# A change to a kernel

A Trainium2 kernel in Tile for eight cores. Each change is traced through the code before it is run; then its result is given, and at the end why.

## The inputs

From the reference program:

~~~python
kernel_name = 'mk_xattn_ffn_d1_seqx_r4_17b2b6'
~~~

The reference program's inputs, by name, type and shape, before any split over the cores:

~~~text
x: bfloat16 [1, 2048, 256]
ctx_1024: bfloat16 [1, 1601, 256]
L0_xattn_w1: bfloat16 [256, 1024]
L0_xattn_b1: bfloat16 [1024]
L0_xattn_w2: bfloat16 [1024, 256]
L0_xattn_b2: bfloat16 [256]
L0_xattn_g1: bfloat16 [256]
L0_xattn_beta1: bfloat16 [256]
L0_xattn_g2: bfloat16 [256]
L0_xattn_beta2: bfloat16 [256]
L0_xattn_g3: bfloat16 [256]
L0_xattn_beta3: bfloat16 [256]
L0_ffn_wg: bfloat16 [8, 256]
L0_ffn_w1: bfloat16 [8, 512, 256]
L0_ffn_w3: bfloat16 [8, 512, 256]
L0_ffn_w2: bfloat16 [8, 256, 512]
~~~

## The kernel

This version passes the check below.

~~~python
import numpy as np
import ml_dtypes
import concourse.bass as bass
import concourse.tile as tile
from concourse import mybir
BF = mybir.dt.bfloat16
F32 = mybir.dt.float32
ACTF = mybir.ActivationFunctionType
ALU = mybir.AluOpType
AX = mybir.AxisListType
EPS = 1e-5
NEG = -30000.0
def input_shard_spec():
    return {}
def kernel(tc: tile.TileContext, ins: dict, outs: list) -> None:
    nc = tc.nc
    out = outs[0]
    x = ins["x"][0, :, :]
    ctx = ins["ctx_1024"][0, :, :]
    P = 128
    D = 256
    NK = 16
    NC = 13
    NTANH = 4
    pp = np.arange(128)[None, :, None]
    qq = 8 * np.arange(16)[None, None, :] + np.arange(8)[:, None, None]
    diag_np = np.where(pp <= qq, 0.0, NEG).astype(ml_dtypes.bfloat16)
    diag_d = nc.inline_tensor(diag_np, name="diagmask")
    identf_d = nc.inline_tensor(np.eye(128).astype(np.float32), name="identity32")
    ident_d = nc.inline_tensor(np.eye(128).astype(ml_dtypes.bfloat16), name="identity")
    pid_s = nc.sync.partition_id()
    pid_g = nc.gpsimd.partition_id()
    from contextlib import ExitStack
    es = ExitStack()
    with es:
        const = es.enter_context(tc.tile_pool(name="const", bufs=1))
        work = es.enter_context(tc.tile_pool(name="work", bufs=3))
        small = es.enter_context(tc.tile_pool(name="small", bufs=6))
        psS = es.enter_context(tc.tile_pool(name="psS", bufs=6, space=bass.MemoryType.PSUM))
        psO = es.enter_context(tc.tile_pool(name="psO", bufs=1, space=bass.MemoryType.PSUM))
        psT = es.enter_context(tc.tile_pool(name="psT", bufs=1, space=bass.MemoryType.PSUM))
        nc.scalar.preload_act_table_set("natural_log_exp_and_others")
        ident = const.tile([P, P], BF, name="ident")
        nc.gpsimd.dma_start(out=ident[:], in_=ident_d[:, :])
        dmask = const.tile([P, 16], BF, name="dmask")
        nc.gpsimd.dma_start(out=dmask[:], in_=diag_d[bass.ds(pid_g, 1), :, :].rearrange("c p i -> p (c i)"))
        xq = const.tile([P, 2, D], BF, name="xq")
        nc.sync.dma_start(
            out=xq[:],
            in_=x.rearrange("(t p c) d -> p t c d", c=8, p=P)[:, :, bass.ds(pid_s, 1), :].rearrange("p t c d -> p t (c d)"),
        )
        xk = const.tile([P, NK, D], BF, name="xk")
        for g in range(4):
            nc.sync.dma_start(out=xk[:, 4 * g:4 * g + 4, :], in_=x[512 * g:512 * g + 512, :].rearrange("(j p) d -> p j d", p=P))
        vecs = const.tile([16, P], BF, name="vecs")
        for r, nme, n in ((0, "L0_xattn_g1", 2), (2, "L0_xattn_beta1", 2), (4, "L0_xattn_g2", 2), (6, "L0_xattn_beta2", 2), (8, "L0_xattn_b1", 8)):
            nc.sync.dma_start(out=vecs[r:r + n, :], in_=ins[nme][:].rearrange("(r p) -> r p", p=P))
        wgn = const.tile([8, D], BF, name="wgn")
        nc.sync.dma_start(out=wgn[:], in_=ins["L0_ffn_wg"][:, :])
        identf = const.tile([P, P], F32, name="identf")
        nc.sync.dma_start(out=identf[:], in_=identf_d[:, :])
        rows = {}
        for nme in ("L0_xattn_g1", "L0_xattn_beta1", "L0_xattn_g2", "L0_xattn_beta2", "L0_xattn_b2", "L0_xattn_g3", "L0_xattn_beta3"):
            tt = const.tile([P, D], BF, name="row_" + nme[9:])
            nc.sync.dma_start(out=tt[:], in_=ins[nme][:][None, :].to_broadcast([P, D]))
            rows[nme[9:]] = tt
        ones = const.tile([P, 512], BF, name="ones")
        nc.vector.memset(ones[:], 1.0)
        epst = const.tile([P, 1], F32, name="epst")
        nc.vector.memset(epst[:], EPS)
        mhalf = const.tile([P, 1], F32, name="mhalf")
        nc.vector.memset(mhalf[:], -0.5)
        warm = psO.tile([P, 512], F32, name="o")
        for i in range(14):
            nc.tensor.matmul(warm[:], lhsT=ones[:, 0:P], rhs=ones[:], start=True, stop=True)
        mask = const.tile([P, 9 * P], BF, name="mask")
        nc.gpsimd.memset(mask[:, 0:1024], 0.0)
        for jj in range(1, 8):
            nc.gpsimd.memset(mask[:, 128 * jj:128 * jj + 16 * jj], NEG)
        nc.gpsimd.tensor_copy(
            out=mask[:].rearrange("p (a b) -> p a b", b=144)[:, :, 0:16],
            in_=dmask[:, None, :].to_broadcast([P, 8, 16]),
        )
        yv = const.tile([P, NK, D + 2], BF, name="yv")
        nc.vector.memset(yv[:, :, D:D + 1], 1.0)
        cv = const.tile([P, NC, D + 2], BF, name="cv")
        nc.vector.memset(cv[:, :, D:D + 1], 1.0)
        def stats(src, n):
            mv = small.tile([P, n, 2], F32, name="mv%d" % n)
            for j in range(n):
                st = small.tile([P, 6], F32, name="bst")
                nc.vector.bn_stats(out=st[:], in_=src(j))
                nc.vector.bn_aggr(out=mv[:, j, :], in_=st[:])
            rstd = small.tile([P, n, 1], F32, name="rstd%d" % n)
            nc.scalar.activation(rstd[:], mv[:, :, 1:2], ACTF.Ln, bias=epst[:])
            nc.scalar.activation(rstd[:], rstd[:], ACTF.Exp, scale=-0.5)
            return mv, rstd
        def normalize(dst, src, mv, rstd, j):
            nc.vector.tensor_scalar(out=dst, in0=src, scalar1=mv[:, j, 0:1], scalar2=rstd[:, j, :], op0=ALU.subtract, op1=ALU.mult)
        yf = const.tile([P, 2, D], F32, name="yf")
        yq = const.tile([P, 2, D], BF, name="yq")
        dl = const.tile([P, 2, D], BF, name="dl")
        sd = const.tile([P, 2, 1], F32, name="sd")
        junk = const.tile([P, D], BF, name="junk")
        yqT = const.tile([P, 2, 2, P], BF, name="yqT")
        def query(t):
            mv, rs = stats(lambda j: xq[:, t, :], 1)
            normalize(yq[:, t, :], xq[:, t, :], mv, rs, 0)
            pq = psT.tile([P, 2, P], BF, name="pst")
            for k in range(2):
                nc.tensor.transpose(pq[:, k, :], yq[:, t, k * P:(k + 1) * P], ident[:])
            nc.vector.tensor_scalar_mul(yqT[:, t, :, :], pq[:], 1.0 / 16.0)
            return mv, rs
        def query_low(t, mv, rs):
            nc.gpsimd.tensor_scalar(out=yf[:, t, :], in0=xq[:, t, :], scalar1=mv[:, 0, 0:1], scalar2=rs[:, 0, :], op0=ALU.subtract, op1=ALU.mult)
            nc.gpsimd.tensor_sub(dl[:, t, :], yf[:, t, :], yq[:, t, :])
            nc.scalar.activation(junk[:], yq[:, t, :], ACTF.Square, scale=0.25, accum_out=sd[:, t, :])
        yT = const.tile([P, NK, 2, P], BF, name="yT")
        def keys(g):
            mv, rs = stats(lambda j: xk[:, 4 * g + j, :], 4)
            nb = small.tile([P, 4, 1], F32, name="nb")
            nc.vector.scalar_tensor_tensor(out=nb[:], in0=mv[:, :, 0:1], scalar=-1.0, in1=rs[:], op0=ALU.mult, op1=ALU.mult)
            for j in range(4):
                dst = yv[:, 4 * g + j, 0:D]
                src = xk[:, 4 * g + j, :]
                if j == 1:
                    nc.gpsimd.tensor_scalar(out=dst, in0=src, scalar1=rs[:, j, :], scalar2=nb[:, j, :], op0=ALU.mult, op1=ALU.add)
                elif j == 3 and g < 2:
                    normalize(dst, src, mv, rs, j)
                elif j == 3:
                    nc.gpsimd.tensor_scalar(out=dst, in0=src, scalar1=rs[:, j, :], scalar2=nb[:, j, :], op0=ALU.mult, op1=ALU.add)
                else:
                    nc.scalar.activation(dst, src, ACTF.Identity, bias=nb[:, j, :], scale=rs[:, j, :])
            for h in range(2):
                pt = psS.tile([P, 2, 2, P], BF, name="s")
                for j in range(2):
                    for k in range(2):
                        nc.tensor.transpose(pt[:, j, k, :], yv[:, 4 * g + 2 * h + j, k * P:(k + 1) * P], ident[:])
                dst = yT[:, 4 * g + 2 * h:4 * g + 2 * h + 2, :, :]
                if h == 1:
                    nc.scalar.copy(dst, pt[:])
                else:
                    nc.vector.tensor_copy(dst, pt[:])
            return rs
        ct = const.tile([P, 2, 1664], BF, name="ct")
        nc.sync.dma_start_transpose(out=ct[:, :, 0:800], in_=ctx[0:800, :])
        nc.sync.dma_start_transpose(out=ct[:, :, 800:1600], in_=ctx[800:1600, :])
        nc.sync.dma_start(out=cv[:, 0:12, 0:D], in_=ctx[0:1536, :].rearrange("(j p) d -> p j d", p=P))
        nc.sync.dma_start(out=cv[0:65, 12, 0:D], in_=ctx[1536:1601, :])
        wf1 = const.tile([P, 2, 1024], BF, name="wf1")
        nc.sync.dma_start(out=wf1[:], in_=ins["L0_xattn_w1"][:, :].rearrange("(k p) f -> p k f", p=P))
        wf2 = const.tile([P, 8, D], BF, name="wf2")
        nc.sync.dma_start(out=wf2[:], in_=ins["L0_xattn_w2"][:, :].rearrange("(k p) d -> p k d", p=P))
        w1t = const.tile([P, 8, 2, 512], BF, name="w1t")
        w3t = const.tile([P, 8, 2, 512], BF, name="w3t")
        w2t = const.tile([P, 8, 4, 256], BF, name="w2t")
        for e in range(8):
            nc.sync.dma_start_transpose(out=w1t[:, e, :, :], in_=ins["L0_ffn_w1"][e, :, :])
            nc.sync.dma_start_transpose(out=w3t[:, e, :, :], in_=ins["L0_ffn_w3"][e, :, :])
            nc.sync.dma_start_transpose(out=w2t[:, e, :, :], in_=ins["L0_ffn_w2"][e, :, :])
        ctail = const.tile([P, 2, 65], BF, name="ctail")
        def ctx_tail():
            pc = psT.tile([P, 2, 66], BF, name="pst")
            for k in range(2):
                nc.tensor.transpose(pc[:, k, 0:65], cv[0:65, 12, k * P:(k + 1) * P], ident[0:65, 0:65])
            nc.vector.tensor_copy(ctail[:], pc[:, :, 0:65])
        class Att:
            def __init__(self, qT, kT, vals, tiles, masked, own=None):
                self.qT, self.kT, self.vals, self.tiles, self.masked, self.own = qT, kT, vals, tiles, masked, own
                self.banks = [tiles[i:i + 4] for i in range(0, len(tiles), 4)]
                self.S = []
                self.run = None
            def scores(self):
                for bk in self.banks:
                    s = psS.tile([P, 4, P], F32, name="s")
                    self.S.append(s)
                    first = True
                    jj0 = self.masked(bk[0][0])
                    if jj0 is not None:
                        nc.tensor.matmul(s[:].rearrange("p a b -> p (a b)"), lhsT=ident[:], rhs=mask[:, 128 * jj0:128 * jj0 + 512], start=True, stop=False)
                        first = False
                    for i, (j, w) in enumerate(bk):
                        jj = self.masked(j)
                        lo = 0 if jj is None else 16 * jj
                        for k in range(2):
                            nc.tensor.matmul(s[0:w, i, lo:P], lhsT=self.kT(j, k), rhs=self.qT(k)[:, lo:P], start=first, stop=(i == len(bk) - 1 and k == 1))
                            first = False
                    w0 = bk[0][1]
                    n = len(bk)
                    mx = work.tile([P, P], BF, name="mx")
                    if w0 < P:
                        run = self.run
                        nc.vector.tensor_max(run[0:w0, :], s[0:w0, 0, :], run[0:w0, :])
                        continue
                    nc.vector.tensor_reduce(out=mx[:], in_=s[:, 0:n, :].rearrange("p k q -> p q k"), axis=AX.X, op=ALU.max)
                    if self.run is None:
                        self.run = mx
                    else:
                        r2 = work.tile([P, P], BF, name="run")
                        nc.vector.tensor_max(r2[:], self.run[:], mx[:])
                        self.run = r2
            def maxes(self):
                pm = psT.tile([P, P], BF, name="pst")
                nc.tensor.transpose(pm[:], self.run[:], ident[:])
                nm = small.tile([P, 1], F32, name="nm")
                nc.vector.tensor_reduce(out=nm[:], in_=pm[:], axis=AX.X, op=ALU.max, negate=True)
                dg = work.tile([P, P], BF, name="dg")
                nc.vector.tensor_scalar_mul(dg[:], ident[:], nm[:])
                if self.own is not None:
                    nmb = small.tile([P, 1], BF, name="nmb")
                    pd = small.tile([P, 1], F32, name="pd")
                    nc.scalar.activation(pd[:], self.own[0], ACTF.Exp, bias=nm[:])
                    dp = work.tile([P, P], BF, name="dp")
                    nc.vector.tensor_scalar_mul(dp[:], ident[:], pd[:])
                self.p = []
                for b, bk in enumerate(self.banks):
                    w0 = bk[0][1]
                    n = len(bk)
                    s = self.S[b]
                    nc.tensor.matmul(s[0:w0, 0:n, :], lhsT=ones[:, 0:w0], rhs=dg[:, None, :].to_broadcast([P, n, P]), start=False, stop=True, skip_group_check=True)
                    p = work.tile([P, 4, P], BF, name="p", bufs=9)
                    nc.scalar.activation(p[0:w0, 0:n, :], s[0:w0, 0:n, :], ACTF.Exp)
                    self.p.append(p)
                O = psO.tile([P, D + 1], F32, name="o")
                idx = 0
                last = len(self.tiles) - 1
                for b, bk in enumerate(self.banks):
                    for i, (j, w) in enumerate(bk):
                        nc.tensor.matmul(O[:], lhsT=self.p[b][0:w, i, :], rhs=self.vals(j)[0:w, 0:D + 1], start=(idx == 0), stop=(idx == last))
                        if idx == 0 and self.own is not None:
                            nc.tensor.matmul(O[:, 0:D], lhsT=dp[:], rhs=self.own[1], start=False, stop=False, skip_group_check=True)
                        idx += 1
                return O
        def residual(O, res):
            ri = small.tile([P, 1], F32, name="ri")
            nc.vector.reciprocal(ri[:], O[:, D:D + 1])
            r = work.tile([P, D], F32, name="r")
            nc.vector.scalar_tensor_tensor(out=r[:], in0=O[:, 0:D], scalar=ri[:], in1=res, op0=ALU.mult, op1=ALU.add)
            return r
        def lnorm(r, name, pool=True):
            if pool:
                st = small.tile([P, 6], F32, name="bst")
                nc.vector.bn_stats(out=st[:], in_=r[:])
                mv = small.tile([P, 1, 2], F32, name="mvp")
                nc.vector.bn_aggr(out=mv[:, 0, :], in_=st[:])
                ve = small.tile([P, 1], F32, name="ve")
                nc.vector.tensor_scalar_add(ve[:], mv[:, 0, 1:2], EPS)
                rs = small.tile([P, 1, 1], F32, name="rsp")
                nc.gpsimd.tensor_tensor(out=rs[:, 0, :], in0=ve[:], in1=mhalf[:], op=ALU.pow)
            else:
                mv, rs = stats(lambda j: r[:], 1)
            n = work.tile([P, D], F32, name=name)
            normalize(n[:], r[:], mv, rs, 0)
            return n
        def transposed(n, dst, scale, bias):
            pt = psT.tile([P, 2, P], F32, name="pst")
            for k in range(2):
                nc.tensor.transpose(pt[:, k, :], n[:, k * P:(k + 1) * P], identf[:])
            for k in range(2):
                if scale is None:
                    nc.vector.tensor_copy(dst[:, k, :], pt[:, k, :])
                else:
                    nc.vector.tensor_scalar(out=dst[:, k, :], in0=pt[:, k, :], scalar1=scale(k), scalar2=bias(k), op0=ALU.mult, op1=ALU.add)
        def self_att(t):
            if t == 0:
                tl = [(j, P) for j in range(8)]
                mk = lambda j: j
            else:
                tl = [(j, P) for j in range(16)]
                mk = lambda j: j - 8 if j >= 8 else None
            return Att(lambda k: yqT[:, t, k, :], lambda j, k: yT[:, j, k, :], lambda j: yv[:, j, :], tl, mk, own=(sd[:, t, :], dl[:, t, :]))
        def ln1(t, O):
            r = residual(O, yf[:, t, :])
            n1 = lnorm(r, "n1")
            dst = work.tile([P, 2, P], BF, name="q2T")
            transposed(n1, dst, lambda k: g16[:, 0, k:k + 1], lambda k: g16[:, 1, k:k + 1])
            y1 = work.tile([P, D], F32, name="y1")
            nc.gpsimd.tensor_mul(y1[:], n1[:], rows["g1"][:])
            nc.gpsimd.tensor_add(y1[:], y1[:], rows["beta1"][:])
            return dst, y1
        y2T = const.tile([P, 2, 2, P], BF, name="y2T")
        ctl = [(j, P) for j in range(12)] + [(12, 65)]
        def cross_att(q2T):
            return Att(
                lambda k: q2T[:, k, :],
                lambda j, k: ct[:, k, j * P:(j + 1) * P] if j < 12 else ctail[:, k, :],
                lambda j: cv[:, j, :], ctl, lambda j: None)
        def ln2(t, O, y1):
            r = residual(O, y1[:])
            n2 = lnorm(r, "n2")
            transposed(n2, y2T[:, :, t, :], lambda k: cols[:, 4 + k:5 + k], lambda k: cols[:, 6 + k:7 + k])
            y2 = work.tile([P, D], F32, name="y2")
            nc.gpsimd.tensor_mul(y2[:], n2[:], rows["g2"][:])
            nc.gpsimd.tensor_add(y2[:], y2[:], rows["beta2"][:])
            nc.gpsimd.tensor_add(y2[:], y2[:], rows["b2"][:])
            return y2
        hT = const.tile([P, 2, 8, P], BF, name="hT")
        x1 = const.tile([P, 2, D], F32, name="x1")
        xb = const.tile([P, 2, D], F32, name="xb")
        xnTf = const.tile([P, 2, 2, P], F32, name="xnTf")
        xnT = const.tile([P, 2, 2, P], BF, name="xnT")
        we = const.tile([P, 2, 8], F32, name="we")
        def ffn(t, y2):
            for h in range(2):
                ph = psS.tile([P, 4, P], F32, name="s")
                for i in range(4):
                    f = 4 * h + i
                    for k in range(2):
                        nc.tensor.matmul(ph[:, i, :], lhsT=wf1[:, k, f * P:(f + 1) * P], rhs=y2T[:, k, t, :], start=(i == 0 and k == 0), stop=(i == 3 and k == 1))
                for i in range(4):
                    f = 4 * h + i
                    if i % 2 == 0:
                        nc.scalar.activation(hT[:, t, f, :], ph[:, i, :], ACTF.Relu, bias=cols[:, 8 + f:9 + f])
                    else:
                        nc.vector.tensor_scalar(out=hT[:, t, f, :], in0=ph[:, i, :], scalar1=cols[:, 8 + f:9 + f], scalar2=0.0, op0=ALU.add, op1=ALU.max)
            F = psO.tile([P, D + 1], F32, name="o")
            for f in range(8):
                nc.tensor.matmul(F[:, 0:D], lhsT=hT[:, t, f, :], rhs=wf2[:, f, :], start=(f == 0), stop=(f == 7))
            r = work.tile([P, D], F32, name="r")
            nc.vector.tensor_add(r[:], F[:, 0:D], y2[:])
            return r
        def ln34(t, r):
            nc.gpsimd.tensor_add(xb[:, t, :], xq[:, t, :], rows["beta3"][:])
            n3 = lnorm(r, "n3", True)
            t3 = work.tile([P, D], F32, name="t3")
            nc.vector.tensor_mul(t3[:], n3[:], rows["g3"][:])
            nc.vector.tensor_add(x1[:, t, :], t3[:], xb[:, t, :])
            n4 = lnorm(x1[:, t, :], "n4", True)
            pt = psT.tile([P, 2, P], F32, name="pst")
            for k in range(2):
                nc.tensor.transpose(pt[:, k, :], n4[:, k * P:(k + 1) * P], identf[:])
            nc.vector.tensor_copy(xnT[:, t, :, :], pt[:])
            nc.scalar.copy(xnTf[:, t, :, :], pt[:])
        mine = const.tile([P, 2, D], BF, name="mine")
        every = [const.tile([P, 8, D], BF, name="every%d" % t) for t in range(2)]
        ov = out[0, :, :].rearrange("(t p c) d -> p t c d", c=8, p=P)
        def router(t):
            pl = psT.tile([P, 8], F32, name="pst")
            for k in range(2):
                nc.tensor.matmul(pl[:], lhsT=xnTf[:, t, k, :], rhs=wgT[:, k, :], start=(k == 0), stop=(k == 1))
            lg = small.tile([P, 8], F32, name="lg")
            nc.vector.tensor_copy(lg[:], pl[:])
            mx8 = small.tile([P, 8], F32, name="mx8")
            nc.vector.max(mx8[:], lg[:])
            df = small.tile([P, 1], F32, name="df")
            nc.vector.tensor_sub(df[:], mx8[:, 0:1], mx8[:, 1:2])
            th = small.tile([P, 1], F32, name="th")
            nc.scalar.activation(th[:], df[:], ACTF.Tanh, scale=0.5)
            w2 = small.tile([P, 1], F32, name="w2")
            nc.vector.tensor_scalar(out=w2[:], in0=th[:], scalar1=-0.5, scalar2=0.5, op0=ALU.mult, op1=ALU.add)
            wa = small.tile([P, 8], F32, name="wa")
            nc.vector.tensor_scalar(out=wa[:], in0=lg[:], scalar1=mx8[:, 1:2], scalar2=w2[:], op0=ALU.is_ge, op1=ALU.mult)
            wb = small.tile([P, 8], F32, name="wb")
            nc.vector.tensor_scalar(out=wb[:], in0=lg[:], scalar1=mx8[:, 0:1], scalar2=th[:], op0=ALU.is_ge, op1=ALU.mult)
            nc.vector.tensor_add(we[:, t, :], wa[:], wb[:])
            if t == 0:
                nc.vector.tensor_scalar_mul(we[:, 0, 0:NTANH], we[:, 0, 0:NTANH], 0.5)
        def up(t, e):
            p1 = psS.tile([P, 4, P], F32, name="s")
            p3 = psS.tile([P, 4, P], F32, name="s")
            for pp_, wt in ((p1, w1t), (p3, w3t)):
                for i in range(4):
                    for k in range(2):
                        nc.tensor.matmul(pp_[:, i, :], lhsT=wt[:, e, k, i * P:(i + 1) * P], rhs=xnT[:, t, k, :], start=(i == 0 and k == 0), stop=(i == 3 and k == 1))
            gT = work.tile([P, 4, P], BF, name="gT")
            gf = gT[:].rearrange("p a b -> p (a b)")
            p1f = p1[:].rearrange("p a b -> p (a b)")
            p3f = p3[:].rearrange("p a b -> p (a b)")
            if t == 0 and e < NTANH:
                th = work.tile([P, 4 * P], F32, name="thf")
                nc.scalar.activation(th[:], p1f, ACTF.Tanh, scale=0.5)
                u = work.tile([P, 4 * P], F32, name="u")
                nc.vector.scalar_tensor_tensor(out=u[:], in0=th[:], scalar=1.0, in1=p1f, op0=ALU.add, op1=ALU.mult)
                nc.vector.tensor_mul(gf, u[:], p3f)
            else:
                s1 = work.tile([P, 4 * P], BF, name="s1")
                nc.scalar.activation(s1[:], p1f, ACTF.Silu)
                nc.vector.tensor_mul(gf, p3f, s1[:])
            return gT
        def down(t, e, gT):
            py = psS.tile([P, 512], F32, name="s")
            for i in range(4):
                nc.tensor.matmul(py[:, 0:D], lhsT=gT[:, i, :], rhs=w2t[:, e, i, :], start=(i == 0), stop=(i == 3))
            last = e == 7
            nc.vector.scalar_tensor_tensor(out=mine[:, t, :] if last else x1[:, t, :], in0=py[:, 0:D], scalar=we[:, t, e:e + 1], in1=x1[:, t, :], op0=ALU.mult, op1=ALU.add)
        def send(t):
            with tc.collective(replica_groups=[list(range(8))], shared_outs=[every[t][:]], sems=1) as cc:
                (recv,) = cc.sems
                cc.remote_dma_broadcast_einops(every[t][:], mine[:, t, :], remote_sem=recv, repeat="R p f -> S p R f")
                cc.wait_inc(recv, 16, acquire=[every[t][:]])
            nc.sync.dma_start(out=ov[:, t, :, :], in_=every[t][:])
        mv0, rs0 = query(0)
        keys(0)
        rl = keys(1)
        a0 = self_att(0)
        a0.scores()
        query_low(0, mv0, rs0)
        O = a0.maxes()
        pv = psT.tile([P, 16], BF, name="pst")
        nc.tensor.transpose(pv[:], vecs[:], ident[0:16, 0:16])
        cols = const.tile([P, 16], F32, name="cols")
        nc.vector.tensor_copy(cols[:], pv[:, 0:16])
        g16 = const.tile([P, 2, 2], F32, name="g16")
        nc.vector.tensor_scalar_mul(g16[:].rearrange("p a b -> p (a b)"), cols[:, 0:4], 1.0 / 16.0)
        wgT = const.tile([P, 2, 8], F32, name="wgT")
        pw = psT.tile([P, 2, 8], BF, name="pst")
        for k in range(2):
            nc.tensor.transpose(pw[:, k, :], wgn[:, k * P:(k + 1) * P], ident[0:8, 0:8])
        nc.vector.tensor_copy(wgT[:], pw[:])
        q20, y10 = ln1(0, O)
        ctx_tail()
        c0 = cross_att(q20)
        c0.scores()
        O = c0.maxes()
        y20 = ln2(0, O, y10)
        ln34(0, ffn(0, y20))
        mv1, rs1 = query(1)
        keys(2)
        rl = keys(3)
        tht = small.tile([P, 1], F32, name="tht")
        nc.scalar.activation(tht[:], rl[:, 0, :], ACTF.Tanh)
        a1 = self_att(1)
        a1.scores()
        query_low(1, mv1, rs1)
        O = a1.maxes()
        q21, y11 = ln1(1, O)
        c1 = cross_att(q21)
        c1.scores()
        O = c1.maxes()
        y21 = ln2(1, O, y11)
        ln34(1, ffn(1, y21))
        pend = None
        for t in range(2):
            for e in range(8):
                gT = up(t, e)
                if e == 0:
                    router(t)
                if pend is not None:
                    down(*pend)
                    if pend[1] == 7:
                        send(pend[0])
                pend = (t, e, gT)
        down(*pend)
        send(1)
~~~

## The check

Each version is built for the chip and then run in the instruction-level simulator with its race detector on. The run must end, and the outputs must be finite and agree with the reference within bounds. A version can fail by a data race, a semaphore race, a deadlock, NaN or inf, wrong values, a read of memory that it has not written, or a refusal by the build. The simulator fills memory that was never written with NaN and refuses most reads of bytes that still belong to an earlier tile. Tile gives a tile its slot at its first write; tiles of one tag take their slots in the order in which the code first writes them, while other ready work may be reordered; a deadlock over slots is found when the kernel is built.

## Change 1, to the kernel above

~~~diff
--- before.py
+++ after.py
@@ -21,7 +21,6 @@
     D = 256
     NK = 16
     NC = 13
-    NTANH = 4
     pp = np.arange(128)[None, :, None]
     qq = 8 * np.arange(16)[None, None, :] + np.arange(8)[:, None, None]
     diag_np = np.where(pp <= qq, 0.0, NEG).astype(ml_dtypes.bfloat16)
@@ -36,8 +35,8 @@
         const = es.enter_context(tc.tile_pool(name="const", bufs=1))
         work = es.enter_context(tc.tile_pool(name="work", bufs=3))
         small = es.enter_context(tc.tile_pool(name="small", bufs=6))
-        psS = es.enter_context(tc.tile_pool(name="psS", bufs=6, space=bass.MemoryType.PSUM))
-        psO = es.enter_context(tc.tile_pool(name="psO", bufs=1, space=bass.MemoryType.PSUM))
+        psS = es.enter_context(tc.tile_pool(name="psS", bufs=5, space=bass.MemoryType.PSUM))
+        psO = es.enter_context(tc.tile_pool(name="psO", bufs=2, space=bass.MemoryType.PSUM))
         psT = es.enter_context(tc.tile_pool(name="psT", bufs=1, space=bass.MemoryType.PSUM))
         nc.scalar.preload_act_table_set("natural_log_exp_and_others")
         ident = const.tile([P, P], BF, name="ident")
@@ -85,13 +84,19 @@
         nc.vector.memset(yv[:, :, D:D + 1], 1.0)
         cv = const.tile([P, NC, D + 2], BF, name="cv")
         nc.vector.memset(cv[:, :, D:D + 1], 1.0)
+        count = [0]
+        class Unique:
+            def tile(self, shape, dtype, name):
+                count[0] += 1
+                return const.tile(shape, dtype, name="%s_%d" % (name, count[0]))
+        one = Unique()
         def stats(src, n):
-            mv = small.tile([P, n, 2], F32, name="mv%d" % n)
+            mv = one.tile([P, n, 2], F32, name="mv%d" % n)
             for j in range(n):
-                st = small.tile([P, 6], F32, name="bst")
+                st = one.tile([P, 6], F32, name="bst")
                 nc.vector.bn_stats(out=st[:], in_=src(j))
                 nc.vector.bn_aggr(out=mv[:, j, :], in_=st[:])
-            rstd = small.tile([P, n, 1], F32, name="rstd%d" % n)
+            rstd = one.tile([P, n, 1], F32, name="rstd%d" % n)
             nc.scalar.activation(rstd[:], mv[:, :, 1:2], ACTF.Ln, bias=epst[:])
             nc.scalar.activation(rstd[:], rstd[:], ACTF.Exp, scale=-0.5)
             return mv, rstd
@@ -118,7 +123,7 @@
         yT = const.tile([P, NK, 2, P], BF, name="yT")
         def keys(g):
             mv, rs = stats(lambda j: xk[:, 4 * g + j, :], 4)
-            nb = small.tile([P, 4, 1], F32, name="nb")
+            nb = one.tile([P, 4, 1], F32, name="nb")
             nc.vector.scalar_tensor_tensor(out=nb[:], in0=mv[:, :, 0:1], scalar=-1.0, in1=rs[:], op0=ALU.mult, op1=ALU.mult)
             for j in range(4):
                 dst = yv[:, 4 * g + j, 0:D]
@@ -187,30 +192,29 @@
                             first = False
                     w0 = bk[0][1]
                     n = len(bk)
-                    mx = work.tile([P, P], BF, name="mx")
                     if w0 < P:
                         run = self.run
                         nc.vector.tensor_max(run[0:w0, :], s[0:w0, 0, :], run[0:w0, :])
                         continue
+                    mx = one.tile([P, P], BF, name="mx")
                     nc.vector.tensor_reduce(out=mx[:], in_=s[:, 0:n, :].rearrange("p k q -> p q k"), axis=AX.X, op=ALU.max)
                     if self.run is None:
                         self.run = mx
                     else:
-                        r2 = work.tile([P, P], BF, name="run")
+                        r2 = one.tile([P, P], BF, name="run")
                         nc.vector.tensor_max(r2[:], self.run[:], mx[:])
                         self.run = r2
             def maxes(self):
                 pm = psT.tile([P, P], BF, name="pst")
                 nc.tensor.transpose(pm[:], self.run[:], ident[:])
-                nm = small.tile([P, 1], F32, name="nm")
+                nm = one.tile([P, 1], F32, name="nm")
                 nc.vector.tensor_reduce(out=nm[:], in_=pm[:], axis=AX.X, op=ALU.max, negate=True)
-                dg = work.tile([P, P], BF, name="dg")
+                dg = one.tile([P, P], BF, name="dg")
                 nc.vector.tensor_scalar_mul(dg[:], ident[:], nm[:])
                 if self.own is not None:
-                    nmb = small.tile([P, 1], BF, name="nmb")
-                    pd = small.tile([P, 1], F32, name="pd")
+                    pd = one.tile([P, 1], F32, name="pd")
                     nc.scalar.activation(pd[:], self.own[0], ACTF.Exp, bias=nm[:])
-                    dp = work.tile([P, P], BF, name="dp")
+                    dp = one.tile([P, P], BF, name="dp")
                     nc.vector.tensor_scalar_mul(dp[:], ident[:], pd[:])
                 self.p = []
                 for b, bk in enumerate(self.banks):
@@ -218,38 +222,38 @@
                     n = len(bk)
                     s = self.S[b]
                     nc.tensor.matmul(s[0:w0, 0:n, :], lhsT=ones[:, 0:w0], rhs=dg[:, None, :].to_broadcast([P, n, P]), start=False, stop=True, skip_group_check=True)
-                    p = work.tile([P, 4, P], BF, name="p", bufs=9)
+                    p = one.tile([P, 4, P], BF, name="p")
                     nc.scalar.activation(p[0:w0, 0:n, :], s[0:w0, 0:n, :], ACTF.Exp)
                     self.p.append(p)
-                O = psO.tile([P, D + 1], F32, name="o")
+                O = psO.tile([P, 512], F32, name="o")
                 idx = 0
                 last = len(self.tiles) - 1
                 for b, bk in enumerate(self.banks):
                     for i, (j, w) in enumerate(bk):
-                        nc.tensor.matmul(O[:], lhsT=self.p[b][0:w, i, :], rhs=self.vals(j)[0:w, 0:D + 1], start=(idx == 0), stop=(idx == last))
+                        nc.tensor.matmul(O[:, 0:D + 1], lhsT=self.p[b][0:w, i, :], rhs=self.vals(j)[0:w, 0:D + 1], start=(idx == 0), stop=(idx == last))
                         if idx == 0 and self.own is not None:
                             nc.tensor.matmul(O[:, 0:D], lhsT=dp[:], rhs=self.own[1], start=False, stop=False, skip_group_check=True)
                         idx += 1
                 return O
         def residual(O, res):
-            ri = small.tile([P, 1], F32, name="ri")
+            ri = one.tile([P, 1], F32, name="ri")
             nc.vector.reciprocal(ri[:], O[:, D:D + 1])
-            r = work.tile([P, D], F32, name="r")
+            r = one.tile([P, D], F32, name="r")
             nc.vector.scalar_tensor_tensor(out=r[:], in0=O[:, 0:D], scalar=ri[:], in1=res, op0=ALU.mult, op1=ALU.add)
             return r
         def lnorm(r, name, pool=True):
             if pool:
-                st = small.tile([P, 6], F32, name="bst")
+                st = one.tile([P, 6], F32, name="bst")
                 nc.vector.bn_stats(out=st[:], in_=r[:])
-                mv = small.tile([P, 1, 2], F32, name="mvp")
+                mv = one.tile([P, 1, 2], F32, name="mvp")
                 nc.vector.bn_aggr(out=mv[:, 0, :], in_=st[:])
-                ve = small.tile([P, 1], F32, name="ve")
+                ve = one.tile([P, 1], F32, name="ve")
                 nc.vector.tensor_scalar_add(ve[:], mv[:, 0, 1:2], EPS)
-                rs = small.tile([P, 1, 1], F32, name="rsp")
+                rs = one.tile([P, 1, 1], F32, name="rsp")
                 nc.gpsimd.tensor_tensor(out=rs[:, 0, :], in0=ve[:], in1=mhalf[:], op=ALU.pow)
             else:
                 mv, rs = stats(lambda j: r[:], 1)
-            n = work.tile([P, D], F32, name=name)
+            n = one.tile([P, D], F32, name=name)
             normalize(n[:], r[:], mv, rs, 0)
             return n
         def transposed(n, dst, scale, bias):
@@ -272,9 +276,9 @@
         def ln1(t, O):
             r = residual(O, yf[:, t, :])
             n1 = lnorm(r, "n1")
-            dst = work.tile([P, 2, P], BF, name="q2T")
+            dst = one.tile([P, 2, P], BF, name="q2T")
             transposed(n1, dst, lambda k: g16[:, 0, k:k + 1], lambda k: g16[:, 1, k:k + 1])
-            y1 = work.tile([P, D], F32, name="y1")
+            y1 = one.tile([P, D], F32, name="y1")
             nc.gpsimd.tensor_mul(y1[:], n1[:], rows["g1"][:])
             nc.gpsimd.tensor_add(y1[:], y1[:], rows["beta1"][:])
             return dst, y1
@@ -289,7 +293,7 @@
             r = residual(O, y1[:])
             n2 = lnorm(r, "n2")
             transposed(n2, y2T[:, :, t, :], lambda k: cols[:, 4 + k:5 + k], lambda k: cols[:, 6 + k:7 + k])
-            y2 = work.tile([P, D], F32, name="y2")
+            y2 = one.tile([P, D], F32, name="y2")
             nc.gpsimd.tensor_mul(y2[:], n2[:], rows["g2"][:])
             nc.gpsimd.tensor_add(y2[:], y2[:], rows["beta2"][:])
             nc.gpsimd.tensor_add(y2[:], y2[:], rows["b2"][:])
@@ -302,7 +306,7 @@
         we = const.tile([P, 2, 8], F32, name="we")
         def ffn(t, y2):
             for h in range(2):
-                ph = psS.tile([P, 4, P], F32, name="s")
+                ph = psO.tile([P, 4, P], F32, name="o")
                 for i in range(4):
                     f = 4 * h + i
                     for k in range(2):
@@ -313,16 +317,16 @@
                         nc.scalar.activation(hT[:, t, f, :], ph[:, i, :], ACTF.Relu, bias=cols[:, 8 + f:9 + f])
                     else:
                         nc.vector.tensor_scalar(out=hT[:, t, f, :], in0=ph[:, i, :], scalar1=cols[:, 8 + f:9 + f], scalar2=0.0, op0=ALU.add, op1=ALU.max)
-            F = psO.tile([P, D + 1], F32, name="o")
+            F = psO.tile([P, 512], F32, name="o")
             for f in range(8):
                 nc.tensor.matmul(F[:, 0:D], lhsT=hT[:, t, f, :], rhs=wf2[:, f, :], start=(f == 0), stop=(f == 7))
-            r = work.tile([P, D], F32, name="r")
+            r = one.tile([P, D], F32, name="r")
             nc.vector.tensor_add(r[:], F[:, 0:D], y2[:])
             return r
         def ln34(t, r):
             nc.gpsimd.tensor_add(xb[:, t, :], xq[:, t, :], rows["beta3"][:])
             n3 = lnorm(r, "n3", True)
-            t3 = work.tile([P, D], F32, name="t3")
+            t3 = one.tile([P, D], F32, name="t3")
             nc.vector.tensor_mul(t3[:], n3[:], rows["g3"][:])
             nc.vector.tensor_add(x1[:, t, :], t3[:], xb[:, t, :])
             n4 = lnorm(x1[:, t, :], "n4", True)
@@ -338,23 +342,21 @@
             pl = psT.tile([P, 8], F32, name="pst")
             for k in range(2):
                 nc.tensor.matmul(pl[:], lhsT=xnTf[:, t, k, :], rhs=wgT[:, k, :], start=(k == 0), stop=(k == 1))
-            lg = small.tile([P, 8], F32, name="lg")
+            lg = one.tile([P, 8], F32, name="lg")
             nc.vector.tensor_copy(lg[:], pl[:])
-            mx8 = small.tile([P, 8], F32, name="mx8")
+            mx8 = one.tile([P, 8], F32, name="mx8")
             nc.vector.max(mx8[:], lg[:])
-            df = small.tile([P, 1], F32, name="df")
+            df = one.tile([P, 1], F32, name="df")
             nc.vector.tensor_sub(df[:], mx8[:, 0:1], mx8[:, 1:2])
-            th = small.tile([P, 1], F32, name="th")
+            th = one.tile([P, 1], F32, name="th")
             nc.scalar.activation(th[:], df[:], ACTF.Tanh, scale=0.5)
-            w2 = small.tile([P, 1], F32, name="w2")
+            w2 = one.tile([P, 1], F32, name="w2")
             nc.vector.tensor_scalar(out=w2[:], in0=th[:], scalar1=-0.5, scalar2=0.5, op0=ALU.mult, op1=ALU.add)
-            wa = small.tile([P, 8], F32, name="wa")
+            wa = one.tile([P, 8], F32, name="wa")
             nc.vector.tensor_scalar(out=wa[:], in0=lg[:], scalar1=mx8[:, 1:2], scalar2=w2[:], op0=ALU.is_ge, op1=ALU.mult)
-            wb = small.tile([P, 8], F32, name="wb")
+            wb = one.tile([P, 8], F32, name="wb")
             nc.vector.tensor_scalar(out=wb[:], in0=lg[:], scalar1=mx8[:, 0:1], scalar2=th[:], op0=ALU.is_ge, op1=ALU.mult)
             nc.vector.tensor_add(we[:, t, :], wa[:], wb[:])
-            if t == 0:
-                nc.vector.tensor_scalar_mul(we[:, 0, 0:NTANH], we[:, 0, 0:NTANH], 0.5)
         def up(t, e):
             p1 = psS.tile([P, 4, P], F32, name="s")
             p3 = psS.tile([P, 4, P], F32, name="s")
@@ -366,16 +368,9 @@
             gf = gT[:].rearrange("p a b -> p (a b)")
             p1f = p1[:].rearrange("p a b -> p (a b)")
             p3f = p3[:].rearrange("p a b -> p (a b)")
-            if t == 0 and e < NTANH:
-                th = work.tile([P, 4 * P], F32, name="thf")
-                nc.scalar.activation(th[:], p1f, ACTF.Tanh, scale=0.5)
-                u = work.tile([P, 4 * P], F32, name="u")
-                nc.vector.scalar_tensor_tensor(out=u[:], in0=th[:], scalar=1.0, in1=p1f, op0=ALU.add, op1=ALU.mult)
-                nc.vector.tensor_mul(gf, u[:], p3f)
-            else:
-                s1 = work.tile([P, 4 * P], BF, name="s1")
-                nc.scalar.activation(s1[:], p1f, ACTF.Silu)
-                nc.vector.tensor_mul(gf, p3f, s1[:])
+            s1 = work.tile([P, 4 * P], BF, name="s1")
+            nc.scalar.activation(s1[:], p1f, ACTF.Silu)
+            nc.vector.tensor_mul(gf, p3f, s1[:])
             return gT
         def down(t, e, gT):
             py = psS.tile([P, 512], F32, name="s")
@@ -391,9 +386,10 @@
             nc.sync.dma_start(out=ov[:, t, :, :], in_=every[t][:])
         mv0, rs0 = query(0)
         keys(0)
-        rl = keys(1)
+        keys(1)
         a0 = self_att(0)
         a0.scores()
+        mv1, rs1 = query(1)
         query_low(0, mv0, rs0)
         O = a0.maxes()
         pv = psT.tile([P, 16], BF, name="pst")
@@ -407,34 +403,34 @@
         for k in range(2):
             nc.tensor.transpose(pw[:, k, :], wgn[:, k * P:(k + 1) * P], ident[0:8, 0:8])
         nc.vector.tensor_copy(wgT[:], pw[:])
-        q20, y10 = ln1(0, O)
-        ctx_tail()
-        c0 = cross_att(q20)
-        c0.scores()
-        O = c0.maxes()
-        y20 = ln2(0, O, y10)
-        ln34(0, ffn(0, y20))
-        mv1, rs1 = query(1)
         keys(2)
-        rl = keys(3)
-        tht = small.tile([P, 1], F32, name="tht")
-        nc.scalar.activation(tht[:], rl[:, 0, :], ACTF.Tanh)
+        keys(3)
         a1 = self_att(1)
         a1.scores()
         query_low(1, mv1, rs1)
+        ctx_tail()
+        q20, y10 = ln1(0, O)
+        c0 = cross_att(q20)
+        c0.scores()
         O = a1.maxes()
         q21, y11 = ln1(1, O)
+        O = c0.maxes()
+        y20 = ln2(0, O, y10)
         c1 = cross_att(q21)
         c1.scores()
+        r = ffn(0, y20)
         O = c1.maxes()
+        sil = one.tile([P, 1], F32, name="sil")
+        nc.scalar.activation(sil[0:64, :], c1.p[-1][0:64, 0, 0:1], ACTF.Silu)
+        ln34(0, r)
+        router(0)
         y21 = ln2(1, O, y11)
         ln34(1, ffn(1, y21))
+        router(1)
         pend = None
         for t in range(2):
             for e in range(8):
                 gT = up(t, e)
-                if e == 0:
-                    router(t)
                 if pend is not None:
                     down(*pend)
                     if pend[1] == 7:
~~~

### Trace

1. Hunks in order.
   - `NTANH = 4` goes.
   - PSUM: `psS` goes from 6 to 5 buffers, `psO` from 1 to 2, and `psT` stays at 1.
   - A class `Unique` hands out `const` tiles under numbered names. `stats`, `nb`, `mx`, `run`, `nm`, `dg`, `pd`, `dp`, `p`, `ri`, `r`, the `lnorm` tiles, `q2T`, `y1`, `y2`, `t3` and the router tiles move to it.
   - `mx` is created after the narrow-bank `continue`, and `nmb` goes.
   - `O` and `F` become `[P, 512]`, and `ph` moves from `psS` tag "s" to `psO` tag "o".
   - The halving of `we` and the tanh branch of `up` go.
   - The main sequence interleaves t=0 and t=1, adds the dummy `sil`, drops `tht`, and calls `router` before the expert loop.

2. Names. Is `NTANH` still read? Its readers were `if t == 0 and e < NTANH` and the halving slice, and both are deleted. `rl` was read only by the deleted `tht` line. `nmb` was never read. `one` is bound before `stats` first runs. `p` loses `bufs=9`, so every call fits `tile(self, shape, dtype, name)`.

3. Do the tiles from `Unique` share a slot, given `const` has `bufs=1`? The call has no assigned variable and passes `name="%s_%d"`. The `rows` loop assigns seven tiles to one variable `tt` in the same pool, distinguishes them only by `name=`, and keeps all seven live, so a name makes its own tag. The counter makes each name distinct, and no fixed name such as `row_g1` can equal one. Each tile therefore has its own bytes, and reuse hazards disappear.

4. SBUF space, bytes per partition.
   - Old `const`: the three expert weights take 49152. `xk`, `yv`, `cv`, `yT`, `ct` take 38004. `wf1`, `wf2`, `hT`, `every` take 20480. The rest is about 24.8 thousand, for a total near 132500.
   - New: `p` 14 × 1024 = 14336; `mx` 12 × 256 = 3072; `run` 8 × 256 = 2048; `dg` and `dp` 1536; `r` 6 × 1024 = 6144; `n1` to `n4` 8192; `q2T` 1024; `y1`, `y2`, `t3` 6144; about 93 small tiles at 32 bytes, 3000.
   - That adds about 45500. `work` keeps `gT` and `s1`, 6144.
   - The sum is near 184000, against about 208 KiB = 212992 usable according to the Trainium skill's SBUF page. It fits with some 28 KB to spare.

5. PSUM space: 5 + 2 + 1 = 8 slots. The largest tile of each tag is 2048 bytes or less: `s[P,4,P]` and `[P,512]` F32 are 2048, `ph` is 2048 and the `psT` tiles are at most 1024. Eight banks exist, so it is exactly full.

6. Slots of "s". First writes in code order: keys(0) 2, keys(1) 2, a0 2, keys(2) 2, keys(3) 2, a1 4, c0 4, c1 4, then `up`/`down`. The `keys` tiles are released by their copies into `yT`. a0's two are released by the Exps of `a0.maxes()`, which stands before `keys(2)`.
   The hard point: a1 holds 4 and c0's first bank takes the fifth. c0's second bank needs a release, and that comes only from the Exps in `a1.maxes()`, written after `c0.scores()`. Is this a cycle?

7. What `a1.maxes()` needs: `self.run`, made by DVE from a1's four banks; the "pst" slot for `pm`; `ident` and `ones`; private `dg`, `dp`, `p`; and an "o" slot. None of this depends on c0. It takes no new "s" slot, because the max subtraction writes into `self.S[b]`. Other ready work may be scheduled around an instruction that lacks a slot, so the `pm` transpose, the subtraction and the Exps proceed while c0's bank 1 waits. Each Exp frees one slot: c0 banks 1, 2, 3 then take those of a1 banks 0, 1, 2. There is no cycle, provided that reordering holds for the PE work here.

8. Does "pst", with one slot, close a cycle through this? Its order is pq(0), pq(1), a0 `pm`, `pv`, `pw`, `pc`, ln1(0) `pt`, a1 `pm`, ln1(1) `pt`, c0 `pm`, ln2(0) `pt`, c1 `pm`, ln34(0) `pt`, `pl`(0), and then t=1. Before a1's `pm` stand `pc`, which needs only `cv` and `ident`, and ln1(0)'s `pt`, which needs a0's `O`, `yf` and `g16`. Neither needs c0's banks. c0's `pm` needs c0's run, which needs a1's Exps, already reachable. ln2(0) needs c0's `O`. Each entry depends only on earlier ones.

9. Slots of "o", two: warm, a0.O, a1.O, c0.O, ph0, ph1, F(0), c1.O, ph0, ph1, F(1).
   - a1.O takes the second slot or warm's. c0.O waits for a0.O, read last by `residual` in ln1(0).
   - ph0 waits for a1.O, released in ln1(1). ph1 waits for c0.O, released in ln2(0).
   - F(0) waits for ph0, released by its Relu and max readers. c1.O waits for ph1.
   
   No releaser needs a later "o" tile. `ffn(0)` needs c0.O through `y2T`, not c1.

10. c1: `c1.scores()` comes after `c0.maxes()` in code, so c0's four slots are freed by earlier work. Expert loop: `up(0,0)` takes 2, `up(0,1)` takes 2, `py` of `down(0,0)` makes 5. The first two are freed by Silu and the multiply, and a middle trip repeats this. At the last `down`, only its `py` is needed. The count holds with 5.

11. Unwritten reads. `O[:, 0:D + 1]` writes columns 0 to 256, and `residual` reads 0:D and D:D+1. `F[:, 0:D]` is read over 0:D. `sil` reads `c1.p[-1][0:64, 0, 0:1]`; the last bank has w0 = 65 and n = 1, so the Exp wrote `p[0:65, 0:1, :]`. The read is covered, and nobody reads `sil`. The narrow bank reads and writes `run[0:65, :]`, written in full by `r2` from banks 1 and 2, before `pm`.

12. Accumulation bits. The PSUM page states that a matmul with `first_mm` clears its bank over the quadrants written. In `scores` only the first matmul of a bank has `start=True`; the subtraction adds with `start=False` into columns already written. A new tile in an old slot again begins with `start=True`. In `O`, the `dp` matmul follows the first value matmul on columns whose bits are set. `ph` starts once per bank in the same way. Interleaved groups occupy different banks, since two live tiles never share one.

13. Values. In the deleted branch, `(tanh(p1/2)+1)*p1*p3` equals twice silu(p1)·p3, and `we` was halved for those experts. Now Silu gives the plain product and `we` stays whole: the same result. Both sides were removed together. The ScalarE page warns that a function missing from the active set gives garbage, but the compiler back end places loads before activations that need one. The sets here (exp/ln, tanh, silu) stay under 8.

14. Moved reads. `router(0)` reads `xnTf[:, 0]`, written by `ln34(0, r)` just before, and `wgT`, written earlier. `down` reads `we` after both routers. `query(1)` before `query_low(0)`: `mv0, rs0` keep their own tiles, and `yq[:, 1]`, `yqT[:, 1]` are disjoint. `query_low(1)` writes `yf`, `dl`, `sd` for t=1 before `a1.maxes()` and ln1(1). `y10`, `y11` and `r` are private. Each rebinding of `O` comes after its previous user.

15. Collective: `send(0)` still follows `down(0,7)`, and `mine`, `every`, `recv` are untouched. All PSUM work stays off GpSimd: its moved operands, `ve`, `mhalf`, `n1`, `y1` among them, lie in SBUF.

16. Weighing. No certain fault was found. The riskiest place is c0's second score bank, which takes a slot freed only by code written later. Step 7 closes it: `a1.maxes()` writes into `self.S[b]` and needs no new "s" slot, so it is ready work. The remaining doubt is a slot deadlock at build. The forecast is a pass.

Verdict before the run: it passes the check (chance of passing: 77 in 100).

### Result

The version passed the check.

## Why change 1 passed

A near version read memory that it had not written, or went out of bounds:

~~~text
concourse.bass_interp.WorkerFailure: Worker process crashed during simulation: 1 (exit code 1), 2 (exit code 1), 3 (exit code 1), 4 (exit code 1), 5 (exit code 1), 6 (exit code 1), 7 (exit code 1), 8 (exit code 1)
Worker 1 raised RuntimeError: Attempt to read data for sbuf tensor p_107_802 (id: 159) accessed memory that's partially uninitialized
(The other workers' errors are in this exception's `raised`, and on stderr.)
~~~

From that version to this one:

~~~diff
--- before.py
+++ after.py
@@ -422,5 +422,5 @@
         O = c1.maxes()
         sil = one.tile([P, 1], F32, name="sil")
-        nc.scalar.activation(sil[:], c1.p[-1][:, 0, 0:1], ACTF.Silu)
+        nc.scalar.activation(sil[0:64, :], c1.p[-1][0:64, 0, 0:1], ACTF.Silu)
         ln34(0, r)
         router(0)
~~~

The place where it could most easily have broken is the new dummy activation on `c1.p[-1]`. The last bank of `ctl` is the single tile `(12, 65)`, so `w0 = 65` and `n = 1`, and the only writer of that `p` is `nc.scalar.activation(p[0:w0, 0:n, :], s[0:w0, 0:n, :], ACTF.Exp)`. Partitions 0 to 64 of column block 0 are written; partitions 65 to 127 never are. Since `p` now comes from `one.tile`, it has bytes of its own.

The line that keeps it right is `nc.scalar.activation(sil[0:64, :], c1.p[-1][0:64, 0, 0:1], ACTF.Silu)`: it reads 64 partitions, all written. The near version read `c1.p[-1][:, 0, 0:1]`, 128 partitions, 63 of them unwritten. Its message names tensor `p_107_802` as "partially uninitialized", which fits that operand, as the one line that differs. The rule, that reading unwritten bytes can stop the run, comes from the check and the message.

The slots of "s" also hold: five buffers carry a1's four banks and c0's first, and the Exps of `a1.maxes()` free a1's slots, since its subtraction writes into `self.S[b]` without a new tile.

On a chip. No chip run of this version is shown, and a pass in the simulator leaves that open.

The trace in hindsight. The forecast was right. Step 11 decided it: the Exp wrote `p[0:65, 0:1, :]`, and the read of 64 partitions lies inside. Step 7 closed the other risk, the slots of "s"; its proviso "provided that reordering holds" rested on the check's sentence that other ready work may be reordered, and the pass settles that the build found no deadlock. No step's conclusion is false; step 15 miscounts `mhalf` as moved, though it is the same `const` tile in SBUF as before.

To carry over. When an added instruction reads a tile only for a side effect, compare its partition range with what the tile's writer covered on its narrowest trip, here 65 of 128 partitions.
